# A change to a kernel

A Trainium2 kernel in raw Bass. Each change is traced through the code before it is run; then its result is given, and at the end why.

## The inputs

From the reference program:

~~~python
kernel_name = 'mk_seq_preln_d1_jaxref_r4_45ac32'
~~~

The reference program's inputs, by name, type and shape:

~~~text
L0_attn_x: float32 [2, 2048, 256]
L0_attn_W_B: float32 [16, 256]
L0_attn_W_C: float32 [16, 256]
L0_attn_W_dt1: float32 [64, 256]
L0_attn_W_dt2: float32 [256, 64]
L0_attn_b_dt2: float32 [256]
L0_attn_log_A: float32 [256, 16]
L0_attn_D_skip: float32 [256]
L0_ffn_Wr: float32 [256, 8]
L0_ffn_br: float32 [8]
L0_ffn_W1: float32 [8, 256, 1024]
L0_ffn_b1: float32 [8, 1024]
L0_ffn_W2: float32 [8, 1024, 256]
L0_ffn_b2: float32 [8, 256]
~~~

## The kernel

This version passes the check below. Parts that the changes do not touch are left out, as marked.

~~~python
from contextlib import ExitStack
from itertools import accumulate
import numpy as np
import concourse.bass as bass
from concourse import mybir
F32 = mybir.dt.float32
BF16 = mybir.dt.bfloat16
U32 = mybir.dt.uint32
ALU = mybir.AluOpType
ACT = mybir.ActivationFunctionType
AX = mybir.AxisListType
P = 128
B, T, D = 2, 2048, 256
N = 16
R = 64
E, H = 8, 1024
ROWS = B * T
TC = 512
NC = T // TC
NQ = B * NC
TI = TC // P
# ... lines 22 to 29 stand in the diff
KEPT = [m // N % NC < NC - 1 for m in range(N * NQ)]
# ... lines 31 to 38 stand in the diff
HEAD = 12
LEVELS = BATCHES[0][1] * TI
# ... lines 41 to 47 stand in the diff
for _name, _w in SMALL.items():
    OFF[_name] = (_at, _at + _w)
    _at += _w
SW = _at
FIRST = ("xn0", "xn1", "bcd", "dt2_0", "brow", "dt2_1", "vlast")
# ... lines 53 to 56 left out
def hops(q):
    if q + 1 < NQ:
        at = {1: ("cbt", q), 3: ("xn0", q + 1), 4: ("xn1", q + 1), 5: ("bcd", q + 1), 6: ("brow", q + 1),
              7: ("dt2_0", q + 1), 10: ("dt2_1", q + 1), 13: ("u01", q), 14: ("u23", q), 15: ("vlast", q + 1)}
        if q:
            at |= {8: ("xnr0", q - 1), 9: ("xnr1", q - 1), 11: ("route", q - 1)}
        if q == BATCHES[0][1] + 1:
            at |= {0: ("rank", BATCHES[0][1] - 1)}
    else:
        at = {1: ("cbt", q), 3: ("u01", q), 4: ("u23", q), 6: ("lists", 0), 8: ("xnr0", q - 1), 9: ("xnr1", q - 1),
              10: ("route", q - 1), 13: ("turn", 0), 15: ("rank", 6)}
    return at
TAIL = LATE
HOP, BANK, BEFORE, READ = {}, {}, {}, {}
_read = {"free": 0, "freev": 0}
_on = [None, None, None]
for _hop in ([(name, 0) for name in FIRST] + [x for q in range(NQ) for _, x in sorted(hops(q).items())]
# ... lines 74 to 86 left out
    elif _name == "rank":
        READ[_hop] = ("slot", [b for _, b in BATCHES].index(_q + 1) + 1)
    else:
        _by = "freev" if _name in ("u01", "u23") else "free"
        _read[_by] += 1
        READ[_hop] = (_by, _read[_by])
# ... lines 93 to 98 stand in the diff
    return POOL_BEFORE[max(g, 0)]
def vector_before(g):
    return max(g, 0) - pool_before(g)
# ... lines 102 to 113 left out
def build(nc, x, small, w1, w2, b2, out):
    with ExitStack() as ctx:
        def sb(name, shape, dt=F32):
            return ctx.enter_context(nc.sbuf_tensor(name, shape, dt))
        def ps(name, shape):
            return ctx.enter_context(nc.psum_tensor(name, shape, F32))
        def sem(name):
            return ctx.enter_context(nc.semaphore(name))
        xrows = x.rearrange("b t d -> (b t) d")
        outrows = out.rearrange("b t d -> (b t) d")
        token_rows = nc.dram_tensor("token_rows", [ROWS, 2 * D], F32, kind="Internal").ap()
        lists = nc.dram_tensor("lists", [E * ROWS, 1], F32, kind="Internal").ap()
        c_rows = nc.dram_tensor("c_rows", [2, N, TC], F32, kind="Internal").ap()
        sm = sb("sm", [P, SW])
        def col(name, a=0, b=None):
            lo, hi = OFF[name]
            return sm[:, lo + a:(hi if b is None else lo + b)]
        ident = col("ident")
        w1_sb = sb("w1_sb", [P, KD, E * H])
        w2_sb = sb("w2_sb", [P, E * KH * D])
        b2_sb = sb("b2_sb", [P, E * D])
        negA = sb("negA", [P, KD * N])
        invA = sb("invA", [P, KD * N])
        table_of_u = col("skip")
        tri_bf = sb("tri_bf", [P, P], BF16)
        ones_bf = sb("ones_bf", [P, P], BF16)
        def x_ahead(q):
# ... lines 141 to 147 stand in the diff
        HB, HC, AT, CT = 0, NH, NH + NHC, NH + NHC + NA
        A = [ring(AT + i) for i in range(NA)]
        hb = [ring(HB + i) for i in range(NH)]
        hc = [ring(HC + i) for i in range(NHC)]
        RINGS = (E * KH * D - ring_at) // TC
        CbX = sb("CbX", [P, (CT + NB - RINGS) * TC])
        Cb = [ring(CT + i) if CT + i < RINGS else CbX[:, (CT + i - RINGS) * TC:(CT + i - RINGS + 1) * TC]
              for i in range(NB)]
        def hb_of(g):
            return hb[pool_before(g) % NH]
        def last_of_pair(m):
            a = ring_at + pool_before(KD * m) % NH * TC
# ... lines 160 to 167 stand in the diff
        vlast = [sb(f"vlast{b}", [P, KD * N]) for b in range(B)]
        xins = [sb(f"xin{b}", [P, TI * D]) for b in range(B)]
        xin = [xins[b][:, :].rearrange("p (i d) -> p i d", d=D) for b in range(B)]
        xnTs = sb("xnT", [P, KD * TC])
        xnT = [xnTs[:, h * TC:(h + 1) * TC] for h in range(KD)]
        tail = sb("tail", [P, TI * D])
        dts = [sb(f"dt{b}", [P, KD * TC]) for b in range(B)]
        mag = sb("mag", [P, KD * TC])
        bcds = sb("bcd", [P, TC])
        bcd = bcds[0:CBD + 1, :]
        hlast = [sb(f"hlast{b}", [P, ITEMS]) for b in range(B)]
        z = [sb(f"z{h}", [P, TC]) for h in range(KD)]
        cbt = z[0][0:N + 1, :]
        row = sb("row", [P, TI, 2 * D])
        xnrTs = sb("xnrT", [P, KD * TC])
        xnrT = [xnrTs[:, h * TC:(h + 1) * TC] for h in range(KD)]
# ... lines 184 to 200 left out
        runs = [stx[:, 0:E * (LEVELS + 1)]] + [sb(f"run{a}", [P, E * ((b - a) * TI + 1)])[:, :]
                                               for a, b in BATCHES[1:]]
# ... lines 203 to 207 left out
        yo = [CbX[:, i * D:(i + 1) * D] for i in range(4)]
        mrow = [bcds[:, :], mag[:, 0:2 * D], mag[:, 2 * D:4 * D], Csbs[:, H:H + 2 * D]]
# ... lines 210 to 212 left out
        cum = col("tri", 0, E + 1)
        ntile = col("tri", 16, 16 + E)
        ntok = col("tri", 24, 24 + E)
        early = col("tri", 120, 120 + E)
        red = col("tri", 32, 33)
        zeros = tail[:, 0:BAND]
        big = tail[:, 0:TC]
        big2 = tail[:, TC:2 * TC]
        tile_e = col("tri", 40, 40 + MT)
        tile_c = col("tri", 80, 80 + MT)
# ... lines 223 to 227 left out
        WW = ps("WW", [P, NW * 512])
        bank = [WW[:, i * 512:(i + 1) * 512] for i in range(NW)]
        misc = [ps(f"misc{i}", [P, 512]) for i in range(2)]
# ... lines 231 to 238 stand in the diff
        yps = misc
        s_small = sem("small_loaded")
        s_w = sem("w1_loaded")
# ... lines 242 to 262 left out
        s_C = [sem(f"C_spread{i}") for i in range(NB)]
        s_pab = sem("softplus_abs")
        s_pm = sem("softplus_log")
        s_pms = sem("softplus_exp")
        s_dt = sem("dt_ready")
# ... lines 268 to 273 stand in the diff
        s_hl = sem("h_last_kept")
        s_hlv = sem("h_last_kept_by_vector")
        s_hc = sem("hC_ready")
        s_Cs = sem("C_copied")
# ... lines 278 to 315 left out
        def _(eng):
            def load_x(q):
                eng.dma_start(xin[q % 2], xrows[q * TC:(q + 1) * TC, :].rearrange("(i p) d -> p i d", p=P))\
                   .then_inc(s_x, 16)
            def store_rows(q):
                eng.wait_ge(s_xn2, q + 1)
                eng.dma_start(token_rows[q * TC:(q + 1) * TC, :].rearrange("(i p) d -> p i d", p=P),
# ... lines 323 to 326 left out
                wait_read(eng, "bcd", q)
                eng.dma_start(c_rows[q % 2], bcd[0:N, :]).then_inc(s_crow, 16)
            def spread_C(m):
# ... lines 330 to 337 stand in the diff
                for n in range(N):
                    spread_C(N * q + n)
                    if n == 4 and 0 < q and q + 1 < NQ:
                        eng.wait_ge(s_wv, ITEMS * q)
# ... lines 342 to 349 left out
                    if 0 <= N * q + n - NB < 20:
                        load_weights(N * q + n - NB)
# ... lines 352 to 366 left out
            def refill(i):
                a = ring_at + i * TC
                eng.dma_start(w2_sb[:, a:a + TC], w2[:, a:a + TC]).then_inc(s_w2b, 16)
# ... lines 370 to 385 stand in the diff
                    if 0 <= g - 4 - (end - NHC):
                        eng.wait_ge(s_y, g - 4 + 1)
                        refill(HC + (g - 4) % NHC)
            eng.wait_ge(s_far, 1)
            eng.dma_start(lists.rearrange("(p c) o -> p (c o)", p=P), farf).then_inc(s_init, 16)
            for q in range(1, NQ):
                eng.dma_start(x_ahead(q), xrows[q * TC:(q + 1) * TC, :]
                              .rearrange("(i p) d -> p i d", p=P)).then_inc(s_ahead[q - 1], 16)
            eng.dma_start(b2_sb[:, band_at:], b2[:, band_at:]).then_inc(s_b2, 16)
# ... lines 395 to 403 left out
        def _(eng):
# ... lines 405 to 408 left out
            eng.memset(zeros, 0.0).then_inc(s_pconst, 1)
# ... lines 410 to 413 left out
            def rstd(which, count):
                eng.wait_ge(s_var[which], count)
                wait(eng, (s_xn, s_xn2)[which], count - 1)
                eng.tensor_tensor(ve[which][:, :], mv[which][:, :, 1], eps[:, :], ALU.add)
                eng.tensor_tensor(nm[which][:, :], zero[:, 0:1].to_broadcast([P, TI]), mv[which][:, :, 0],
                                  ALU.subtract).then_inc(s_eps, 1)
# ... lines 420 to 425 left out
                eng.tensor_tensor(nm[which][:, :], nm[which][:, :], rs[which][:, :], ALU.mult)\
                   .then_inc(s_rs[which], 1)
            def start_ahead():
                eng.wait_ge(s_varx, 1)
                eng.tensor_tensor(vex[:, :], mvx[:, :, 1], eps[:, 0:1].to_broadcast([P, AH]), ALU.add)
                eng.tensor_tensor(nmx[:, :], zero[:, 0:1].to_broadcast([P, AH]), mvx[:, :, 0],
                                  ALU.subtract).then_inc(s_eps, 1)
                own["n"] += 1
            def rstd_ahead(q):
                tiles = slice((q - 1) * TI, q * TI)
# ... lines 436 to 440 left out
                eng.tensor_tensor(sgx[:, tiles], vex[:, tiles], rnx[:, q - 1, 0:TI], ALU.mult)
                eng.tensor_tensor(rnx[:, q - 1, TI:2 * TI], nmx[:, tiles], rnx[:, q - 1, 0:TI], ALU.mult)\
                   .then_inc(s_rsx, 1)
            def row_products(q, b):
                wait_read(eng, "brow", q)
                if q:
                    eng.wait_ge(s_full, HOP["cbt", q - 1] + 1)
                eng.tensor_tensor(cbrow[:, :, 0:N], brow[b][:, :, 0:N], brow[b][:, :, N:2 * N], ALU.mult)\
# ... lines 449 to 468 stand in the diff
                eng.wait_ge(s_Cs, i + 1)
                wait(eng, s_y, g - NHC + 1)
                eng.tensor_tensor(hc[g % NHC], hb_of(g), Csb[i % NCS][:, :], ALU.mult).then_inc(s_hcp, 1)
            def enlist(batch, tiles):
                wait_alone(eng, s_slot, batch + 1, s_pconst)
                for k in tiles:
                    eng.indirect_dma_start(
                        out=lists, out_offset=bass.IndirectOffsetOnAxis(ap=slotu[:, k:k + 1], axis=0),
                        in_=col("tok0", k, k + 1), in_offset=None).then_inc(s_scat, 16)
            def emit(q):
# ... lines 479 to 486 stand in the diff
                            keep_h(m - 1)
                    if pooled(KD * m):
                        make_hc(KD * m)
                    if first and 1 <= n < NQ:
                        rstd_ahead(n)
                    if n == 14 and not last:
# ... lines 493 to 499 left out
                    if last and n < 2:
                        enlist(0, (n + 14,))
                    if last and 8 <= n < 11:
                        gather(n - 8, n - 8, 0)
                        b1_copy(n - 8, n - 8)
            def gather(t, u, r):
# ... lines 506 to 508 left out
                listed = BATCHES[0][1] * TC if isinstance(t, int) and t < SURE else ROWS
                c = eng.value_load(tile_cu[0:1, bass.ds(t, 1)], min_val=0, max_val=E * CAP)
                wait(eng, s_yo, t - 3)
# ... lines 512 to 517 left out
            def b1_copy(t, u):
                wait(eng, s_g, t - 3)
# ... lines 520 to 523 left out
                eng.indirect_dma_start(
                    out=outrows, out_offset=bass.IndirectOffsetOnAxis(ap=ocol[u][:, :], axis=0),
                    in_=yo[u], in_offset=None,
                    bounds_check=ROWS - 1, oob_is_err=False).then_inc(s_out[u], 16)
# ... lines 528 to 535 stand in the diff
            make_hc(ITEMS * NQ - 1)
            eng.wait_ge(s_hcp, POOL_BEFORE[-1])
            def step(t, u, r):
# ... lines 539 to 554 left out
        def _(eng):
            eng.preload_act_table_set("natural_log_exp_and_others")
            eng.wait_ge(s_small, 16)
            eng.activation(negA[:, :], col("logA"), ACT.Exp).then_inc(s_Ae, 1)
            def evac(name, q):
# ... lines 560 to 563 left out
                elif name == "bcd":
                    wait(eng, s_crow, 16 * q)
                    eng.activation(bcd[0:CBD, :], source[0:CBD, :], ACT.Copy).then_inc(s_free, 1)
# ... lines 567 to 569 left out
                elif name in ("dt2_0", "dt2_1"):
                    h = int(name[-1])
                    eng.activation(mag[:, h * TC:(h + 1) * TC], source[:, :], ACT.Abs).then_inc(s_pab, 1)
                elif name == "vlast":
                    eng.activation(vlast[b][:, :], source[:, 0:KD * N], ACT.Copy).then_inc(s_free, 1)
# ... lines 575 to 578 left out
            def soft_exp(q, h):
                part = slice(h * TC, (h + 1) * TC)
                eng.wait_ge(s_pab, KD * q + h + 1)
                eng.activation(mag[:, part], mag[:, part], ACT.Exp, scale=-1.0).then_inc(s_pms, 1)
            def soft_log(q, h):
                part = slice(h * TC, (h + 1) * TC)
                eng.wait_ge(s_pms, KD * q + h + 1)
                eng.activation(mag[:, part], mag[:, part], ACT.Ln, bias=1.0).then_inc(s_pm, 1)
            def norm1(q, tiles, rs, nm):
                for i in tiles:
                    ins = eng.activation(xin[q % B][:, i, :], xin[q % B][:, i, :], ACT.Identity,
# ... lines 590 to 592 left out
            def norm2(q, tiles):
                if 0 in tiles:
                    eng.wait_ge(s_rs[1], q + 1)
                for i in tiles:
                    ins = eng.activation(row[:, i, 0:D], row[:, i, D:2 * D], ACT.Identity,
                                         scale=rs[1][:, i:i + 1], bias=nm[1][:, i:i + 1])
# ... lines 599 to 606 stand in the diff
                   .then_inc(s_Cs, 1)
# ... lines 608 to 615 stand in the diff
                eng.activation(A[g % NA], dts[q % B][:, h * TC:(h + 1) * TC], ACT.Exp,
                               scale=negA[:, h * N + n:h * N + n + 1]).then_inc(s_a, 1)
            def emit(q):
                first, last, at = q == 0, q == NQ - 1, hops(q)
                for n in range(N):
                    m = N * q + n
                    for h in range(KD):
                        if pooled(KD * m + h):
                            copy_C(KD * m + h)
                    exp_a(KD * m + 2)
                    if n == 0 and not first:
                        evac("vlast", q)
                    exp_a(KD * m + 3)
                    if n - 1 in at and at[n - 1][0] not in UNEVACUATED:
                        evac(*at[n - 1])
                    if not last:
# ... lines 632 to 670 left out
            eng.wait_ge(s_wv, ITEMS * (NQ - 1))
# ... lines 672 to 676 left out
            def gelus(t, u):
                eng.wait_ge(s_b1, t + 1)
                wait(eng, s_yp, t - 1)
# ... lines 680 to 696 left out
        def _(eng):
            def fill(name, q):
                b, to, before = q % B, spot(name, q), BEFORE[name, q]
# ... lines 700 to 705 left out
                if name in ("xn0", "xn1"):
# ... lines 707 to 710 left out
                    for i in range(TI):
                        mm = eng.transpose(to[:, i * P:(i + 1) * P], xin[b][:, i, h * P:(h + 1) * P], ident)
                elif name == "bcd":
                    wait_read(eng, "xn1", q)
                    for h in range(KD):
                        mm = eng.matmul(to[0:CBD, :], col("wcd", h * CBD, (h + 1) * CBD), xnT[h],
                                        start=(h == 0), stop=(h == KD - 1))
                elif name == "brow":
                    wait_read(eng, "bcd", q)
                    for i in range(TI):
                        mm = eng.transpose(to[:, i * 2 * N:(i + 1) * 2 * N], bcd[0:2 * N, i * P:(i + 1) * P],
                                           ident[0:2 * N, 0:2 * N])
                elif name in ("dt2_0", "dt2_1"):
                    h = int(name[-1])
                    wait_read(eng, "bcd", q)
                    mm = eng.matmul(to[:, :], col("wdt2", h * P, (h + 1) * P)[0:CBD + 1, :], bcd[:, :], start=True,
                                    stop=True)
                elif name == "vlast":
                    eng.wait_ge(s_cb, 2 * q + 2)
                    for h in range(KD):
                        mm = eng.matmul(to[:, h * N:(h + 1) * N], xin[b][:, TI - 1, h * P:(h + 1) * P], blast[:, :],
                                        start=True, stop=True)
                elif name == "cbt":
                    eng.wait_ge(s_cb, 2 * q + 1)
                    for i in range(TI):
                        mm = eng.transpose(to[0:N + 1, i * P:(i + 1) * P], cbrow[:, i, :], ident)
                elif name in ("u01", "u23"):
                    wait_read(eng, "cbt", q)
                    for i in range(2):
                        k = i + (2 if name == "u23" else 0)
                        mm = eng.matmul(to[:, i * D:(i + 1) * D], cbt[:, k * P:(k + 1) * P],
                                        table_of_u[0:N + 1, :], start=True, stop=True)
                elif name in ("xnr0", "xnr1"):
                    h = int(name[-1])
                    eng.wait_ge(s_xn2, q + 1)
                    for i in range(TI):
                        mm = eng.transpose(to[:, i * P:(i + 1) * P], row[:, i, h * P:(h + 1) * P], ident)
                elif name == "route":
                    wait_read(eng, "xnr1", q)
                    for i in range(TI):
                        for h in range(KD):
                            mm = eng.matmul(to[:, i * E:(i + 1) * E], xnrT[h][:, i * P:(i + 1) * P],
                                            col("wr", h * E, (h + 1) * E), start=(h == 0), stop=(h == KD - 1))
                elif name == "rank":
# ... lines 755 to 757 left out
                    totals = to[:, 128:128 + (tiles + 1) * E].rearrange("p (e i) -> p i e", i=tiles + 1)
                    eng.wait_ge(s_oh, batch + 1)
                    eng.matmul(to[:, 0:tiles * E], tri_bf[:, :], chosen, start=True, stop=True)
                    mm = eng.matmul(totals[:, 1:, :], ones_bf[:, :], onehot[:, 0:tiles, :], start=True, stop=True)
                elif name == "lists":
                    eng.wait_ge(s_lists, 16 * (q + 1))
                    for i in range(E * CAP // P):
                        mm = eng.transpose(to[:, i * P:(i + 1) * P], lists_in[:, i * P:(i + 1) * P], ident)
                elif name == "turn":
                    for t in range(2):
                        eng.wait_ge(s_row[t], 16)
                        for h in range(KD):
# ... lines 770 to 798 stand in the diff
                    eng.wait_ge(s_hc, vector_before(g) + 1)
                if j == 0:
                    wait(eng, s_z, 2 * q)
                for i in range(TI):
                    at = i * D + h * P
                    mm = eng.matmul(YY[:, at:at + P], hc[g % NHC][:, i * P:(i + 1) * P], ident, is_transpose=True,
                                    start=(j == 0 and i % 2 == 0), stop=(j == ITEMS - 1), skip_group_check=True)
                mm.then_inc(s_y, 1)
            def emit(q):
# ... lines 808 to 817 stand in the diff
            for i in range(80):
                eng.matmul(bank[1][:, 0:P], ones_bf[:, :], ones_bf[:, :], start=True, stop=True)
            for i in range(24):
                r = 64 * (i % 2)
                eng.matmul(bank[i % 2][:, 0:BAND], zeros[r:r + 64, 0:P], zeros[r:r + 64, 0:BAND], start=True, stop=True)
            eng.wait_ge(s_small, 16)
            eng.wait_ge(s_ones, 1)
            for name in FIRST[:-1]:
                fill(name, 0)
                if name == "xn1":
                    eng.wait_ge(s_const, 1)
                    for h in range(KD):
# ... lines 830 to 837 stand in the diff
            def turn_x(t, u, r):
                eng.wait_ge(s_row[u], 16 * (r + 1))
                if isinstance(t, int) and t == 2:
                    eng.wait_ge(s_z, 2 * NQ)
                wait(eng, s_xT, t)
                for h in range(KD):
                    mm = eng.transpose(xTps[:, h * P:(h + 1) * P], mrow[u][:, h * P:(h + 1) * P], ident)
                mm.then_inc(s_xTp, 1)
            def hidden(t, u):
                if isinstance(t, int) and t < 2:
                    for g in range(ITEMS * NQ - NW + 2 * t, ITEMS * NQ - NW + 2 * t + 2):
                        if pooled(g):
                            eng.wait_ge(s_h, g + 1)
                        else:
                            eng.wait_ge(s_hc, vector_before(g) + 1)
# ... lines 853 to 857 left out
                wait(eng, s_g, t - 1)
                for j in range(KH):
                    for h in range(KD):
                        mm = eng.matmul(hps[u % 2][:, j * P:(j + 1) * P], w1c[u % 2][h][:, j * P:(j + 1) * P],
                                        xT[u % 2][:, h * P:(h + 1) * P],
                                        start=(h == 0), stop=(h == KD - 1))
                    if j % 4 == 3:
                        mm.then_inc(s_hps, 1)
            def outputs(t, u):
                if isinstance(t, int) and t == 0:
                    eng.wait_ge(s_w2a, 16 * 4)
                    eng.wait_ge(s_w2b, 16 * RINGS)
# ... lines 870 to 873 left out
                wait(eng, s_ys, t - 1)
                for j in range(KH):
                    mm = eng.matmul(yps[u % 2][:, 0:D], hT[u % 2][:, j * P:(j + 1) * P],
                                    w2_sb[:, bass.ds(e * KH * D + j * D, D)],
                                    start=(j == 0), stop=(j == KH - 1))
                mm.then_inc(s_yp, 1)
# ... lines 880 to 900 left out
        def _(eng):
# ... lines 902 to 910 left out
            def aggregate(which, count):
                wait(eng, (s_xn, s_xn2)[which], count)
# ... lines 913 to 916 left out
            def ln1_stats(q, tiles):
                eng.wait_ge(s_x, 16 * (q + 1))
                for i in tiles:
                    stats(0, i, xin[q % B][:, i, :])
            eng.memset(bcd[CBD:CBD + 1, :], 1.0).then_inc(s_ones, 1)
# ... lines 922 to 924 left out
            for i in range(2):
                ins = eng.tensor_scalar(xin[0][:, i, :], xin[0][:, i, :], rs[0][:, i:i + 1], nm[0][:, i:i + 1], ALU.mult,
# ... lines 927 to 929 left out
            eng.wait_ge(s_Ae, 1)
            done(eng.tensor_scalar(negA[:, :], negA[:, :], -1.0, None, ALU.mult), "tab")
            done(eng.tensor_scalar(invA[:, :], negA[:, :], 1e-8, None, ALU.add), "tab")
# ... lines 933 to 970 stand in the diff
                part = slice(h * TC, (h + 1) * TC)
                eng.scalar_tensor_tensor(dts[q % B][:, part], spot(f"dt2_{h}", q)[:, :], 0.0, mag[:, part], ALU.max,
                                         ALU.add).then_inc(s_dt, 1)
# ... lines 974 to 977 left out
            def u_times_x(q, which):
                name = ("u01", "u23")[which]
                eng.wait_ge(s_full, HOP[name, q] + 1)
                if which == 0:
                    wait(eng, s_z, 2 * q)
# ... lines 983 to 986 left out
                for i in range(2):
                    k = 2 * which + i
                    ins = eng.scalar_tensor_tensor(tail[:, k * D:(k + 1) * D], spot(name, q)[:, i * D:(i + 1) * D],
                                                   std_of(q, k), xin[q % B][:, k, :], ALU.add, ALU.mult)
                ins.then_inc(s_freev, 1)
            def finish_rows(q, which):
                eng.wait_ge(s_y, ITEMS * (q + 1))
                wait_read(eng, "u23", q)
                wait(eng, s_store, 16 * q)
# ... lines 996 to 1003 left out
            def logits(q):
                rows, mine = spot("route", q), lg[:, q * TI:(q + 1) * TI, :]
# ... lines 1006 to 1058 left out
            def first_table(step):
                part = misc[1]
# ... lines 1061 to 1098 left out
            def emit(q):
                first, last = q == 0, q == NQ - 1
                def between(j, gap):
                    if not first:
# ... lines 1103 to 1108 left out
                        if (j, gap) == ((24, 0) if last else (26, 0)):
                            logits(q - 1)
                    if not last and (j, gap) in ((20, 0), (27, 0)):
                        dt_add(q + 1, int(j == 27))
                    if (j, gap) in (((9, 1), (11, 1)) if last else ((28, 1), (30, 1))):
                        u_times_x(q, j // (11 if last else 30))
# ... lines 1115 to 1120 left out
                    if last and (j, gap) == (15, 0):
                        keep_ids(0)
                    if last and (j, gap) in ((27, 0), (27, 1), (28, 0), (29, 0)):
                        choose(1, 2 * j + gap - 54 - int(j == 29))
                    if last and (j, gap) == (28, 1):
                        eng.wait_ge(s_full, HOP["turn", 0] + 1)
                        eng.tensor_copy(z[0][:, :], spot("turn", 0)).then_inc(s_xT, 2)
                for j in range(ITEMS):
# ... lines 1129 to 1138 stand in the diff
                for i in range(TI):
                    k = (q - 1) * TI + i
                    eng.bn_stats(stx[:, k * 6:(k + 1) * 6], x_ahead(q)[:, i, :]).then_inc(s_ln, 1)
# ... lines 1142 to 1154 left out
            def copy_W1(t, u):
                wait(eng, s_hps, 2 * t - 2)
# ... lines 1157 to 1160 left out
            def copy_xT(t, u):
                eng.wait_ge(s_xTp, t - 1)
                wait(eng, s_hps, 2 * t - 2)
                eng.tensor_copy(xT[u % 2], xTps).then_inc(s_xT, 1)
            eng.wait_ge(s_w, 16 * KD * E)
            eng.wait_ge(s_wv, ITEMS * NQ)
# ... lines 1167 to 1207 left out
            def finish(t, u, r):
                e = eng.value_load(tile_eu[0:1, bass.ds(t, 1)], min_val=0, max_val=E - 1)
                wait(eng, s_out[u], 16 * r)
# ... lines 1211 to 1215 left out
                eng.tensor_tensor(yo[u], yo[u], mrow[u][:, D:2 * D], ALU.add).then_inc(s_yo, 1)
            def step(t, u, r):
                if not (isinstance(t, int) and t + 2 >= MT):
                    copy_W1(t + 2, (u + 2) % 4)
                    if isinstance(t, int) and t == 2:
                        for part in range(4):
                            choose(2, part)
# ... lines 1223 to 1234 left out
def kernel(**inputs):
    import concourse.bacc as bacc
    from concourse.bass_utils import run_bass_kernel_spmd
    a = {k.removeprefix("L0_"): np.asarray(v) for k, v in inputs.items()}
    def halves(w):
        return w.reshape(KD, P, -1).transpose(1, 0, 2).reshape(P, -1)
    f = np.float32
    one = np.arange(P)
    wdt2 = np.zeros((P, D), f)
    wdt2[2 * N:CBD] = a["attn_W_dt2"].T
# ... lines 1245 to 1253 stand in the diff
        wcd=halves(np.concatenate([a["attn_W_C"], a["attn_W_B"], a["attn_W_dt1"]]).T), wdt2=wdt2, skip=skip, band=band,
        last=(one == P - 1).astype(f)[:, None],
        b1=a["ffn_b1"].reshape(E, KH, P).transpose(2, 0, 1).reshape(P, -1),
        tri=(one[:, None] < one[None, :]).astype(f),
        e_less8=np.tile(np.arange(E, dtype=f) - E, (P, 1)),
        e_base=np.tile(np.arange(E, dtype=f) * ROWS, (P, 1)),
        tok0=(np.arange(NQ)[None, :, None] * TC + np.arange(TI)[None, None, :] * P
              + one[:, None, None]).reshape(P, -1).astype(f),
        j128=np.tile(np.arange(32, dtype=f) * P, (P, 1)),
        tile_no=np.tile(np.arange(MT, dtype=f), (P, 1)),
        br=np.tile(a["ffn_br"], (P, 1)))
    assert list(parts) == list(SMALL)
    arrays = {
        "x_in": np.ascontiguousarray(a["attn_x"]),
        "small_in": np.ascontiguousarray(np.concatenate(list(parts.values()), axis=1)),
        "w1_in": np.ascontiguousarray(
            a["ffn_W1"].reshape(E, KD, P, H).transpose(2, 1, 0, 3).reshape(P, KD, E * H)),
        "w2_in": np.ascontiguousarray(
            a["ffn_W2"].reshape(E, KH, P, D).transpose(2, 0, 1, 3).reshape(P, E * KH * D)),
        "b2_in": np.ascontiguousarray(np.tile(a["ffn_b2"].reshape(1, -1), (P, 1))),
# ... lines 1274 to 1281 left out
~~~

## The check

Each version is built for the chip and then run in the instruction-level simulator with its race detector on. The run must end, and the outputs must be finite and agree with the reference within bounds. A version can fail by a data race, a semaphore race, a deadlock, NaN or inf, wrong values, a read of memory that it has not written, or a refusal by the build. The simulator fills memory that was never written with NaN and refuses most reads of bytes that still belong to an earlier tile. The race detector takes semaphore waits and drains, with what follows from them, as order. Queue order serves between TensorE's matmuls and transposes, except in the row-tile case below; on another engine it does not order a compute instruction's write after an earlier compute instruction's read, whatever the distance. It also counts as data races, when nothing orders them, two engines on one PSUM bank and 32-partition quadrant, reads included; two matmuls from different row tiles of one tiling mode into one bank and quadrant; and two Pool instructions in which different Q7 cores both read or both write the same 16 partitions, the cores being counted from each operand's start partition. A wait on an engine's compute instruction covers its earlier compute instructions. Most reads of SBUF or PSUM bytes last written under another tensor's name are refused, padding included.

## Change 1, to the kernel above

~~~diff
--- before.py
+++ after.py
@@ -22,8 +22,8 @@
 KD = D // P
 KH = H // P
 ITEMS = N * KD
-VECTOR_N = [(1, 3, 5, 8, 11, 13)] + [(1, 5, 8, 11)] * 4 + [(1, 3, 5, 8, 11)] * 2 + [(1, 4, 7, 10, 13)]
-POOLED = [g // KD % N not in VECTOR_N[g // ITEMS] for g in range(ITEMS * NQ)]
+VECTOR_UNITS = [(1, 6, 9, 12)] + [(1, 6, 11)] * 6 + [(1, 4, 7, 10, 13)]
+POOLED = [g // KD % N not in VECTOR_UNITS[g // ITEMS] for g in range(ITEMS * NQ)]
 POOL_BEFORE = [0, *accumulate(POOLED)]
 BATCHES = ((0, 4), (4, 7), (7, 8))
 NT = NQ * TI
@@ -31,8 +31,9 @@
 KEPT_POOL = [0, *accumulate(k and POOLED[KD * m] for m, k in enumerate(KEPT))]
 KEPT_VECTOR = [0, *accumulate(k and not POOLED[KD * m] for m, k in enumerate(KEPT))]
 POOL_PAIRS = [m for m in range(N * NQ) if POOLED[KD * m]]
-BAND = P + 1
-NR, NA, NH, NHC, NCS, NW, NB = 4, 4, 8, 8, 3, 4, 6
+HALF = P // 2
+BAND = 2 * (HALF + 1)
+NR, NA, NH, NHC, NCS, NW, NB = 3, 4, 8, 8, 3, 4, 6
 CBD = 2 * N + R
 MT = ROWS // P + E - 1
 SURE = -(-(BATCHES[0][1] * TC - E * (P - 1)) // P)
@@ -41,7 +42,7 @@
 CAP = ROWS // P
 FAR = 1.0e6
 EPS = 1e-5
-SMALL = dict(ident=P, logA=KD * N, wr=KD * E, wcd=KD * CBD, wdt2=D, skip=D, band=BAND, last=1,
+SMALL = dict(ident=P, logA=KD * N, wr=KD * E, wcd=KD * CBD, wdt2=D, skip=D, band=HALF + 1, last=1,
              b1=E * KH, tri=P, e_less8=E, e_base=E, tok0=NT, j128=32, tile_no=MT, br=E)
 OFF = {}
 _at = 0
@@ -93,6 +94,12 @@
 def wait(eng, sem, value):
     if not (isinstance(value, int) and value <= 0):
         eng.wait_ge(sem, value)
+def place(g):
+    q, j = divmod(g, ITEMS)
+    return q, j // 4 * 2 + j % 2, j // 2 % 2
+def last_use(c):
+    q, n = divmod(c, N)
+    return ITEMS * q + n // 2 * 4 + 2 + n % 2
 def pooled(g):
     return POOLED[g]
 def pool_before(g):
@@ -141,7 +148,7 @@
             half, at = divmod((q - 1) * TI * D, E * H)
             return w1_sb[:, half, at:at + TI * D].rearrange("p (i d) -> p i d", d=D)
         ring_at = (E // 4) * KH * D
-        band_at = (NR - 1) * TI * BAND
+        band_at = NR * TI * BAND
         def ring(i):
             a = ring_at + i * TC
             return w2_sb[:, a:a + TC]
@@ -160,8 +167,7 @@
             return w2_sb[:, a:a + KD * TC].rearrange("p (h t) -> p h t", h=KD)[:, :, TC - 1]
         Csbs = sb("Csb", [P, NCS * TC])
         Csb = [Csbs[:, i * TC:(i + 1) * TC] for i in range(NCS)]
-        bands = [b2_sb[:, i * TI * BAND:(i + 1) * TI * BAND].rearrange("p (i t) -> p i t", t=BAND)
-                 for i in range(NR - 1)] + [sb("band3", [P, TI, BAND])[:, :, :]]
+        bands = [b2_sb[:, i * TI * BAND:(i + 1) * TI * BAND].rearrange("p (i t) -> p i t", t=BAND) for i in range(NR)]
         brow = [sb(f"brow{b}", [P, TI, 2 * N])[:, :, :] for b in range(B)]
         cbrow = sb("cbrow", [P, TI, N + 1])
         blast = sb("blast", [P, N])
@@ -231,8 +237,10 @@
         YY = ps("YY", [P, 1024])
         def spot(name, q):
             return (misc[0][:, :], misc[1][:, :], YY[:, 512:1024])[BANK[name, q]]
-        def last_in_banks(g):
-            return WW[:, g % NW * 512:(g % NW + KD) * 512].rearrange("p (h t) -> p h t", h=KD)[:, :, TC - 1]
+        def unit(m):
+            return WW[:, m % 2 * 1024:(m % 2 + 1) * 1024]
+        def w_of(g):
+            return unit(g // 2).rearrange("p (t s) -> p s t", s=2)[:, g % 2, :]
         scratch = misc[1][:, 288:512]
         hps = [WW[:, 0:1024], WW[:, 1024:2048]]
         xTps = YY[:, 0:D]
@@ -268,6 +276,7 @@
         s_cb = sem("cb_rows_ready")
         s_skip = sem("u_table_ready")
         s_R = sem("band_ready")
+        s_wf = sem("w_of_first_halves")
         s_wv = sem("w_ready")
         s_a = sem("a_ready")
         s_h = sem("h_ready")
@@ -330,8 +339,9 @@
                 q, n = divmod(m, N)
                 if n == 0:
                     eng.wait_ge(s_crow, 16 * (q + 1))
-                wait(eng, s_hc, vector_before(KD * (m - NB + 1)))
-                wait(eng, s_Cs, pool_before(KD * (m - NB + 1)))
+                if m >= NB:
+                    wait(eng, s_hc, vector_before(last_use(m - NB) + 1))
+                    wait(eng, s_Cs, pool_before(last_use(m - NB) + 1))
                 eng.dma_start(Cb[m % NB], c_rows[q % 2, n:n + 1, :].to_broadcast([P, TC]))\
                    .then_inc(s_C[m % NB], 16)
             def chunk(q):
@@ -370,16 +380,18 @@
             def refill_rings():
                 end = ITEMS * NQ
                 for g in range(end - 2 * NHC, end + 4):
-                    if g == end - NA - 3:
+                    if g == end - 2:
                         eng.wait_ge(s_wv, end)
                         eng.dma_start(b2_sb[:, 0:band_at], b2[:, 0:band_at]).then_inc(s_b2, 16)
                     if end - NA <= g < end:
                         eng.wait_ge(s_h, g + 1)
                         refill(AT + g % NA)
-                    if g < end and g % KD and g // KD + NB >= N * NQ and CT + g // KD % NB < RINGS:
-                        wait(eng, s_hc, vector_before(g + 1))
-                        wait(eng, s_Cs, pool_before(g + 1))
-                        refill(CT + g // KD % NB)
+                    if g < end and place(g)[2]:
+                        c = place(g)[0] * N + place(g)[1]
+                        if c + NB >= N * NQ and CT + c % NB < RINGS:
+                            wait(eng, s_hc, vector_before(g + 1))
+                            wait(eng, s_Cs, pool_before(g + 1))
+                            refill(CT + c % NB)
                     if g < end and pooled(g) and pool_before(g) + NH >= POOL_BEFORE[-1]:
                         eng.wait_ge(s_hcp, pool_before(g) + 1)
                         refill(HB + pool_before(g) % NH)
@@ -449,20 +461,20 @@
                    .then_inc(s_cb, 1)
                 eng.tensor_tensor(blast[:, :], brow[b][:, TI - 1, N:2 * N], col("last").to_broadcast([P, N]), ALU.mult)\
                    .then_inc(s_cb, 1)
-            def make_band(m):
-                q, n = divmod(m, N)
+            def make_band(pair):
+                q, p = divmod(pair, N // 2)
                 wait_read(eng, "brow", q)
-                wait(eng, s_wv, KD * (m - NR + 1))
-                eng.tensor_tensor(bands[m % NR], col("band").unsqueeze(1).to_broadcast([P, TI, BAND]),
-                                  brow[q % B][:, :, N + n:N + n + 1].to_broadcast([P, TI, BAND]), ALU.mult)\
-                   .then_inc(s_R, 1)
+                wait(eng, s_wv, 4 * (pair - NR + 1))
+                eng.tensor_tensor(bands[pair % NR].rearrange("p i (t s) -> p i t s", s=2),
+                                  col("band").unsqueeze(1).unsqueeze(3).to_broadcast([P, TI, HALF + 1, 2]),
+                                  brow[q % B][:, :, N + 2 * p:N + 2 * p + 2].unsqueeze(2)
+                                  .to_broadcast([P, TI, HALF + 1, 2]), ALU.mult).then_inc(s_R, 1)
             def keep_h(m):
-                q, n = divmod(m, N)
-                eng.wait_ge(s_h, KD * (m + 1))
+                q, n, h = place(2 * m)
+                eng.wait_ge(s_h, 2 * (m + 1))
                 wait_read(eng, "vlast", q)
-                eng.tensor_tensor(hlast[q % B][:, :].rearrange("p (h n) -> p h n", h=KD)[:, :, n], last_of_pair(m),
-                                  vlast[q % B][:, :].rearrange("p (h n) -> p h n", h=KD)[:, :, n], ALU.subtract)\
-                   .then_inc(s_hl, 1)
+                eng.tensor_tensor(hlast[q % B][:, h * N + n:h * N + n + 2], last_of_pair(m),
+                                  vlast[q % B][:, h * N + n:h * N + n + 2], ALU.subtract).then_inc(s_hl, 1)
             def make_hc(g):
                 i = pool_before(g)
                 eng.wait_ge(s_h, g + 1)
@@ -479,8 +491,8 @@
                 b, first, last = q % B, q == 0, q == NQ - 1
                 for n in range(N):
                     m = N * q + n
-                    if m + 3 < N * NQ:
-                        make_band(m + 3)
+                    if m % 2 == 0 and m // 2 + 2 < N // 2 * NQ:
+                        make_band(m // 2 + 2)
                     if m > 0 and pooled(KD * m - 1):
                         make_hc(KD * m - 1)
                         if KEPT[m - 1]:
@@ -528,8 +540,8 @@
             rstd(0, 1)
             eng.tensor_tensor(sg0[:, :], ve[0][:, :], rs[0][:, :], ALU.mult).then_inc(s_sg, 1)
             row_products(0, 0)
-            for m in range(3):
-                make_band(m)
+            for pair in range(2):
+                make_band(pair)
             start_ahead()
             for q in range(NQ):
                 emit(q)
@@ -599,8 +611,8 @@
                 if TI - 1 in tiles:
                     ins.then_inc(s_xn2, 1)
             def copy_C(g):
-                i, m = pool_before(g), g // KD
-                n, h = m % N, g % KD
+                i, (q, n, h) = pool_before(g), place(g)
+                m = N * q + n
                 eng.wait_ge(s_C[m % NB], 16 * (m // NB + 1))
                 wait(eng, s_hcp, i - NCS + 1)
                 eng.activation(Csb[i % NCS][:, :], Cb[m % NB], ACT.Copy, scale=invA[:, h * N + n:h * N + n + 1])\
@@ -608,8 +620,7 @@
             def exp_a(g):
                 if g >= ITEMS * NQ:
                     return
-                q, j = divmod(g, ITEMS)
-                n, h = divmod(j, KD)
+                q, n, h = place(g)
                 if n == 0:
                     eng.wait_ge(s_dt, KD * q + h + 1)
                 wait(eng, s_h, g - NA + 1)
@@ -770,29 +781,40 @@
                             mm = eng.transpose(to[:, t * D + h * P:t * D + (h + 1) * P], mrow[t][:, h * P:(h + 1) * P],
                                                ident)
                 mm.then_inc(s_full, 1)
-            def make_w(g):
-                if g >= ITEMS * NQ:
+            def make_w(m, part):
+                if m >= N * NQ:
                     return
-                m, h = divmod(g, KD)
-                x_rows, bank_of_w = xin[m // N % B], bank[g % NW]
-                if h == 0:
-                    eng.wait_ge(s_R, m + 1)
-                if g >= NW:
-                    if pooled(g - NW):
-                        eng.wait_ge(s_h, g - NW + 1)
-                    else:
-                        eng.wait_ge(s_hc, vector_before(g - NW) + 1)
-                for i in range(TI):
-                    width = min(BAND, TC - i * P)
-                    mm = eng.matmul(bank_of_w[:, i * P:i * P + width], x_rows[:, i, h * P:(h + 1) * P],
-                                    bands[m % NR][:, i, 0:width], start=(i == 0), stop=(i == TI - 1),
-                                    skip_group_check=True)
-                mm.then_inc(s_wv, 1)
+                pair, h = divmod(m, 2)
+                x_rows, band, to = xin[m // N % B], bands[pair % NR], unit(m)
+                def product(r, k, at=0, width=BAND, start=False):
+                    rows = slice(HALF * r, HALF * r + HALF)
+                    a = 2 * (P * k + HALF * r) + at
+                    return eng.matmul(to[:, a:a + width], x_rows[rows, k, h * P:(h + 1) * P],
+                                      band[rows, k, at:at + width], start=start, stop=not start, skip_group_check=True)
+                if part == 0:
+                    if h == 0:
+                        eng.wait_ge(s_R, pair + 1)
+                    if m >= 2:
+                        if pooled(2 * m - 4):
+                            eng.wait_ge(s_h, 2 * m - 2)
+                        else:
+                            eng.wait_ge(s_hc, vector_before(2 * m - 2))
+                    product(0, 0, start=True)
+                    product(1, 2, start=True)
+                    product(0, 1)
+                    product(1, 3, width=2 * HALF)
+                    product(1, 1, at=2 * HALF, width=2).then_inc(s_wf, 1)
+                else:
+                    eng.wait_ge(s_wf, m + 1)
+                    product(0, 2)
+                    product(1, 0)
+                    product(0, 3)
+                    product(1, 1, width=2 * HALF).then_inc(s_wv, 2)
             def add_y(g):
                 if g < 0:
                     return
-                q, j = divmod(g, ITEMS)
-                h = j % KD
+                q, _, h = place(g)
+                j = g % ITEMS
                 if pooled(g):
                     eng.wait_ge(s_hcp, pool_before(g) + 1)
                 else:
@@ -808,10 +830,10 @@
                 at = hops(q)
                 for n in range(N):
                     m = N * q + n
+                    make_w(m + 2, 0)
                     add_y(KD * m - 4)
+                    make_w(m + 2, 1)
                     add_y(KD * m - 3)
-                    make_w(KD * m + 4)
-                    make_w(KD * m + 5)
                     if n in at:
                         fill(*at[n])
             eng.wait_ge(s_pconst, 6)
@@ -830,8 +852,9 @@
                         mm = eng.transpose(bank[0][0:N, h * P:(h + 1) * P], invA[:, h * N:(h + 1) * N], ident)
                     mm.then_inc(s_skip, 1)
             eng.wait_ge(s_skip, 2)
-            for g in range(4):
-                make_w(g)
+            for part in range(2):
+                for m in range(2):
+                    make_w(m, part)
             fill(FIRST[-1], 0)
             for q in range(NQ):
                 emit(q)
@@ -933,38 +956,36 @@
             eng.reciprocal(invA[:, :], invA[:, :]).then_inc(s_const, 1)
             eng.tensor_copy(tri_bf[:, :], col("tri")).then_inc(s_const, 1)
             def scan(g):
-                q, j = divmod(g, ITEMS)
-                n, h = divmod(j, KD)
+                q, n, h = place(g)
                 eng.wait_ge(s_wv, g + 1)
                 eng.wait_ge(s_a, g + 1)
                 pi = pool_before(g)
-                if q % NC and h == 0:
+                if q % NC and g % KD == 0:
                     if pooled(g - ITEMS):
                         eng.wait_ge(s_hl, KEPT_POOL[g // KD - N + 1])
                     else:
                         eng.wait_ge(s_hlv, KEPT_VECTOR[g // KD - N + 1])
                 if pooled(g) and pi >= NH:
-                    if h == 0 and KEPT[POOL_PAIRS[(pi - NH) // KD]]:
+                    if g % KD == 0 and KEPT[POOL_PAIRS[(pi - NH) // KD]]:
                         eng.wait_ge(s_hl, KEPT_POOL[POOL_PAIRS[(pi - NH) // KD] + 1])
                     eng.wait_ge(s_hcp, pi - NH + 1)
-                eng.tensor_tensor_scan(hb_of(g) if pooled(g) else bank[g % NW], bank[g % NW], A[g % NA],
+                eng.tensor_tensor_scan(hb_of(g) if pooled(g) else w_of(g), w_of(g), A[g % NA],
                                        hlast[(q - 1) % 2][:, h * N + n:h * N + n + 1] if q % NC else 0.0,
                                        ALU.add, ALU.mult)\
                    .then_inc(s_h, 1)
             def keep_h(g):
-                q, n = g // ITEMS, g // KD % N
+                q, n, h = place(g - 1)
                 eng.wait_ge(s_h, g + 1)
                 wait_read(eng, "vlast", q)
-                eng.tensor_tensor(hlast[q % B][:, :].rearrange("p (h n) -> p h n", h=KD)[:, :, n], last_in_banks(g - 1),
-                                  vlast[q % B][:, :].rearrange("p (h n) -> p h n", h=KD)[:, :, n], ALU.subtract)\
-                   .then_inc(s_hlv, 1)
+                eng.tensor_tensor(hlast[q % B][:, h * N + n:h * N + n + 2], unit(g // 2)[:, 1022:1024],
+                                  vlast[q % B][:, h * N + n:h * N + n + 2], ALU.subtract).then_inc(s_hlv, 1)
             def make_hc(g):
-                m, h = divmod(g, KD)
-                n = m % N
+                q, n, h = place(g)
+                m = N * q + n
                 eng.wait_ge(s_h, g + 1)
                 eng.wait_ge(s_C[m % NB], 16 * (m // NB + 1))
                 wait(eng, s_y, g - NHC + 1)
-                eng.scalar_tensor_tensor(hc[g % NHC], bank[g % NW], invA[:, h * N + n:h * N + n + 1],
+                eng.scalar_tensor_tensor(hc[g % NHC], w_of(g), invA[:, h * N + n:h * N + n + 1],
                                          Cb[m % NB], ALU.mult, ALU.mult).then_inc(s_hc, 1)
             def dt_add(q, h):
                 eng.wait_ge(s_pm, KD * q + h + 1)
@@ -1129,10 +1150,11 @@
                     g = ITEMS * q + j
                     scan(g)
                     between(j, 0)
-                    if g % KD and not pooled(g) and KEPT[g // KD]:
-                        keep_h(g)
-                    if g and not pooled(g - 1):
+                    if g % KD and not pooled(g):
                         make_hc(g - 1)
+                        if KEPT[g // KD]:
+                            keep_h(g)
+                        make_hc(g)
                     between(j, 1)
             for q in range(1, NQ):
                 eng.wait_ge(s_ahead[q - 1], 16)
@@ -1245,9 +1267,9 @@
     wdt2[CBD] = a["attn_b_dt2"]
     skip = np.zeros((P, D), f)
     skip[N] = a["attn_D_skip"]
-    band = np.zeros((P, BAND), f)
-    band[one, one] = 1.0
-    band[one, one + 1] = -1.0
+    band = np.zeros((P, HALF + 1), f)
+    band[one, one % HALF] = 1.0
+    band[one, one % HALF + 1] = -1.0
     parts = dict(
         ident=np.eye(P, dtype=f), logA=halves(a["attn_log_A"]),
         wr=halves(a["ffn_Wr"]),
~~~

### Trace

1. Hunks in order.
 - VECTOR_UNITS replaces VECTOR_N and sets POOLED per pair of items.
 - BAND goes 129→130 with HALF=64, NR 4→3; the `band` column narrows to 65.
 - `place` and `last_use` give a new item order.
 - `band_at` is NR*TI*BAND; the "band3" tensor goes.
 - `unit` and `w_of` replace per-item PSUM banks; semaphore s_wf is new.
 - spread_C and refill_rings change their waits.
 - Pool: make_band per pair, keep_h on two adjacent columns.
 - Scalar: copy_C and exp_a use `place`.
 - PE: make_w splits into two parts of 64-row products; add_y uses `place`; emit is reordered.
 - Vector: scan, keep_h, make_hc and their order. Host: band values.

2. Item order. `place` gives j=0:(n0,h0), 1:(n1,h0), 2:(n0,h1), 3:(n1,h1), 4:(n2,h0). Unit m=g//2 holds one h and the pair n=2p,2p+1. make_w takes `pair, h = divmod(m, 2)`, which agrees. `last_use(c)` for n=1 is 0+2+1=3, the item (n1,h1); for n=10, 20+2=22. Both are right.

3. PSUM layout. A unit is 1024 fp32, two banks, with column 2t+s. Do products cross a bank? a = 2*(128k+64r)+at. Part 0: (0,0) 0..130, (1,2) 640..770, (0,1) 256..386, (1,3) 896..1024, (1,1,at=128) 512..514. Part 1: (0,2) 512..642, (1,0) 128..258, (0,3) 768..898, (1,1) 384..512. None crosses 512, and none runs past 1024.

4. Row tiles into one bank? Rows 0-63 and 64-127 are different row tiles, which the Trainium skill's PSUM page says collide in one bank × quadrant. Part 0: tile 0 writes only the low bank, tile 1 only the high bank. Part 1 swaps them, after `eng.wait_ge(s_wf, m + 1)`, which the last product of part 0 raises; PE completion of that one covers the earlier ones. Unit m+2 reuses the banks after s_h ≥ 2(m+2)-2 or the matching s_hc, which follow scans that waited on s_wv. The warm-up sends tile 0 to bank 0 and tile 1 to bank 1, so part 0 repeats that pairing and part 1 is behind s_wf. The swap is ordered.

5. Accumulation bits. `product(0, 0, start=True)` clears the low bank and `product(1, 2, start=True)` the high one, each first in its bank. Later products overwrite where the bit is clear and add at two-column overlaps (128, 256, 384 low; 512, 640, 768, 896 high). Column 512 gets the spill of k=1 first, then (0,2) adds. The band is +1 at local t and -1 at t+1, interleaved by s, so w[t]=v[t]-v[t-1] across all block borders. The value is as before.

6. make_band operands: [P,4,65,2] each, three free dims, SBUF only, on Pool. The output 520 columns is contiguous. `brow[..., N+2p:N+2p+2]` gives s. Reuse of a slot waits `4 * (pair - NR + 1)`; s_wv gains 2 per unit, 4 per pair: pair 3 waits 4, so pair 0 is finished. Bands 0 and 1 are made before emit; unit 4 (PE iteration 2) needs pair 2, made by Pool at m=0. At n=12 Pool needs brow of q+1, filled at hop 6.

7. s_wv totals: 2*128=256=ITEMS*NQ. Scan g waits g+1: odd and even thresholds are met only by the unit's +2. b2 refill waits 256 at g=end-2; band_at=3*4*130=1560 < 2048 columns, and the last make_w needs only s_h 252 or its s_hc counterpart, no refill.

8. Vector order. After odd scan g of a Vector unit: make_hc(g-1), keep_h(g), make_hc(g). Can PE overwrite before keep_h reads `[1022:1024]`? PE waits s_hc through make_hc(g), later on Vector than keep_h, so it is covered. Columns 1022,1023 are t=511 for s=0,1, written to hlast[h*N+n..+2]; scan reads hlast at h*N+n. Pool keep_h uses place(2m), and its ring pair starts at an even slot since units are pooled whole. Unit 15 is never a Vector unit, and no tail make_hc is missing.

9. Two-bank Vector access: w_of has step 2 over two banks; the skill's page on advanced details allows reading several PSUM banks in one instruction. In-place fp32 writes reach only one s. make_hc has one PSUM tensor plus SBUF. Operands are legal.

10. C ring. c+6 is loaded after s_hc and s_Cs through last_use(c)+1, covering both h and both engines. Unit 2p needs c=2p+1, loaded after item 4p-9: free to proceed. s_C counts m//NB+1 per slot cannot be met by a later load. In refill_rings, c≥122 has last_use 246, inside the loop from 240.

11. PE emit: make_w(m+2,0) now precedes add_y(2m-4). For a Vector unit m, make_hc(2m+1) waits s_y ≥ 2m-6; PE has already issued through 2m-5, count 2m-4. No cycle. Pool's hc trails similarly by eight ring slots.

12. finish_rows(q-1) waits s_y 32q, reached in PE iteration 16q+1 after make_w(16q+3), which needs Vector unit 1's hc through j=3. A call at j below 3 would block; the call site is in omitted lines. add_y(32q) waits s_z before unit 16q+4 can complete, so the call must fall by j=7. A window from (3,1) to (7,1) stays open; nothing printed violates it.

13. exp_a waits s_dt at n==0 for each h, j=0 and j=2, before later n of that h. add_y starts banks at j=0 for i=0,2; h=1 first arrives at j=2 and overwrites clear bits. hidden waits 252,253 for unit 126 in WW[0:1024], then unit 127: the right halves. Storage shrinks, and one semaphore more is far from 256 on the core, of which some are reserved.

14. Weighing: the riskiest access is two row tiles sharing a unit's banks, closed by `eng.wait_ge(s_wf, m + 1)`. The remaining doubt is a cycle through the unseen finish_rows position. The forecast is a pass.

Verdict before the run: it passes the check (chance of passing: 80 in 100).

### Result

The version passed the check. It also gave the right result on a Trainium2 chip.

## Why change 1 passed

A near version failed with a data race:

~~~text
PsumBankConflict: PSUM bank conflict (core 0): PE WRITE(WW) and the earlier PE WRITE(WW) both use PSUM bank 1, partitions 0-31, and nothing orders them: the earlier instruction is PE instruction #127 and engine PE is only synchronized with PE instructions through #121. PSUM collision: two Tensor Engine matmuls from different row tiles (stationary operands at SBUF partitions 64 and 0, tiling mode 64x128) write the same PSUM bank quadrant (partitions 0-127 and 0-127) without ordering. The PE array runs different row tiles of one tiling mode concurrently; on trn2 this is NRT error 1004 (PSUM_COLLISION) at 4 or more fp32 columns per matmul and silently wrong sums at 1-2 columns.
[cut]
~~~

From that version to this one:

~~~diff
--- before.py
+++ after.py
@@ -277,4 +277,5 @@
         s_skip = sem("u_table_ready")
         s_R = sem("band_ready")
+        s_wf = sem("w_of_first_halves")
         s_wv = sem("w_ready")
         s_a = sem("a_ready")
@@ -803,6 +804,7 @@
                     product(0, 1)
                     product(1, 3, width=2 * HALF)
-                    product(1, 1, at=2 * HALF, width=2)
+                    product(1, 1, at=2 * HALF, width=2).then_inc(s_wf, 1)
                 else:
+                    eng.wait_ge(s_wf, m + 1)
                     product(0, 2)
                     product(1, 0)
~~~

The risky place is a unit's two PSUM banks, written from both row tiles. Part 0 keeps rows 0-63 on the low bank, as in `product(0, 0, start=True)` and `product(0, 1)`. It keeps rows 64-127 on the high bank, with `product(1, 2, start=True)`, `product(1, 3, width=2 * HALF)` and the spill `product(1, 1, at=2 * HALF, width=2)` at columns 512..514. Part 1 swaps them.

The deciding rule stands in the PSUM page and in the message: different row tiles may not write one bank and quadrant at the same time. Queue order between TensorE instructions does not cover this.

Here the last product of part 0 carries `.then_inc(s_wf, 1)`, and part 1 opens with `eng.wait_ge(s_wf, m + 1)`. Matmuls complete in program order, so that one increment covers all of part 0.

The near version lacks the semaphore, the increment and the wait. Its message names bank 1, stationary operands at partitions 64 and 0, and PE synchronized only through #121 while the earlier write is #127. The message does not name the source lines; the pair is likely a rows-64 product of part 0 and `product(0, 2)` of part 1. The near version on a chip: not run. Later reuse of the unit is held by the s_h or s_hc wait in part 0.

The trace in hindsight. The forecast was right. Step 4 decided it: it found the tile swap between the parts and the s_wf wait that orders it, which is the pair of lines the near version lacks. 

Step 12 rested on left-out lines, since the call site of `finish_rows` is not printed; the result settles that doubt, as no deadlock occurs. Step 13's "far from 256" is a guess, because part of the semaphore list is left out; the build accepted it. Step 9 cited support for reading several banks in one instruction, while the scan through `w_of` also writes across two banks. That page speaks of reads only; the skill's SBUF page records fp32 copies on VectorE whose PSUM writes go on into the next bank, and this version's right result on the chip supports it for the scan.

To carry over. When a change splits a matmul's contraction into 64-row tiles, list each product's row tile and PSUM bank, spill columns included. Where a bank passes from one row tile to the other of one tiling mode, look for a wait or an explicit drain that covers the last earlier product, directly or through another engine, since TensorE queue order is not enough there.
